# A change to a kernel

A Trainium2 kernel in raw Bass. Each change is traced through the code before it is run; then its result is given, and at the end why.

## The inputs

From the reference program:

~~~python
kernel_name = 'mk_recurrent_d1_jaxref_r8_5a8500'
~~~

The reference program's inputs, by name, type and shape:

~~~text
L0_attn_x: float32 [16, 512, 128]
L0_attn_time_maa_k: float32 [128]
L0_attn_time_maa_v: float32 [128]
L0_attn_time_maa_r: float32 [128]
L0_attn_time_decay: float32 [16]
L0_attn_time_faaaa: float32 [16]
L0_attn_Wr: float32 [128, 128]
L0_attn_br: float32 [128]
L0_attn_Wk: float32 [128, 128]
L0_attn_bk: float32 [128]
L0_attn_Wv: float32 [128, 128]
L0_attn_bv: float32 [128]
L0_attn_Wo: float32 [128, 128]
L0_attn_bo: float32 [128]
L0_ffn_gate_W: float32 [8, 128]
L0_ffn_w1_e: float32 [8, 128, 512]
L0_ffn_w3_e: float32 [8, 128, 512]
L0_ffn_w2_e: float32 [8, 512, 128]
L0_ffn_w1_s: float32 [8, 128, 64]
L0_ffn_w3_s: float32 [8, 128, 64]
L0_ffn_w2_s: float32 [8, 64, 128]
~~~

## The kernel

This version passes the check below. Parts that the changes do not touch are left out, as marked.

~~~python
from contextlib import ExitStack
import numpy as np
import concourse.bass as bass
from concourse import mybir
F32, F16, I32 = mybir.dt.float32, mybir.dt.float16, mybir.dt.int32
ALU = mybir.AluOpType
ACT = mybir.ActivationFunctionType
AX = mybir.AxisListType.X
P = 128
HEADS, HD = 16, 8
Q = 32
CH = P // Q
HPG = Q // HD
SEQ = 512
TPS = SEQ // P
EXPERTS, WIDTH = 8, 512
FC = WIDTH // P
EW = 3 * WIDTH
UNIT = 256
XS = SEQ + 2
SW = 2.0 ** 8
SA = 2.0 ** 8
SS = 2.0 ** 4
SY = 2.0 ** 6
CONST = {}
# ... lines 26 to 52 left out
def build(nc, nb, x, decay, per_head, maa, wT, bias, bias_rows, gateT, w1e, w3e, w2e, w1s, w3s, w2s, const, out):
    NTOK = nb * SEQ
    NT = NTOK // P
    SHARED = NTOK // UNIT
    ROUTED = 2 * NTOK // UNIT + EXPERTS - 1
    NU = SHARED + ROUTED
    NG = nb // 4
    NA = TPS * NG
    TPU = UNIT // P
    NTHR = NTOK // UNIT
    rows_in = nc.dram_tensor("sorted_rows", (ROUTED * UNIT, P), F32, kind="Internal").ap()
    rows_out = nc.dram_tensor("sorted_results", (ROUTED * UNIT, P), F32, kind="Internal").ap()
    ctx = ExitStack()
    with ctx:
        def sb(name, shape, dt=F32):
            return ctx.enter_context(nc.sbuf_tensor(name, shape, dt))
        def carve(*regions):
            left = [[r, 0] for r in regions]
            def take(shape, dt=F32):
                n = int(np.prod(shape[1:]))
                words = n if dt != F16 else n // 2
                for r in left:
                    if r[1] + words <= r[0].shape[1]:
                        v = r[0][:, r[1]:r[1] + words]
                        r[1] += words
                        break
                else:
                    raise ValueError("no room")
                if dt != F32:
                    v = v.bitcast(dt)
                names = "abc"[:len(shape) - 1]
                if len(names) > 1:
                    v = v.rearrange(f"p ({' '.join(names)}) -> p {' '.join(names)}", **dict(zip(names, shape[1:])))
                return v
            return take
        sems, waited = {}, {}
        def sem(name):
            if name not in sems:
                sems[name] = ctx.enter_context(nc.semaphore(name))
            return sems[name]
        def done(instruction, name, n=1):
            instruction.then_inc(sem(name), n)
        def wait(eng, name, n):
            key = (str(eng.engine), name)
            if n > waited.get(key, 0):
                waited[key] = n
                eng.wait_ge(sem(name), n)
        cst = sb("cst", [P, const.shape[1]])
        def C(name):
            at, n = CONST[name]
            return cst[:, at:at + n]
# ... lines 104 to 110 left out
        ffn = sb("ffn", [P, NT, P])
        before = sb("before", [P, P], F16)
# ... lines 113 to 121 left out
        psum = [ctx.enter_context(nc.psum_tensor(f"bank{i}", [P, 512], F32)) for i in range(8)]
        NXB = 3
# ... lines 124 to 127 left out
        take = carve(hidden[:, :])
# ... lines 129 to 132 left out
        NYB = 3
        ybuf = sb("ybuf", [P, NYB, TPU, P])
        take = carve(ffn[:, NT // 2:, :].rearrange("p a b -> p (a b)"))
        lg = take([P, NT, EXPERTS])
        ta = take([P, NT, EXPERTS])
# ... lines 138 to 142 left out
        zsum = sb("zsum", [P, NT])
        gates = [sb(f"gates{k}", [P, NT]) for k in range(2)]
        incl = take([P, EXPERTS, NT])
        posn = take([P, NT, EXPERTS])
# ... lines 147 to 162 left out
        wtmp = early([P, HEADS, Q])
        wk = sb("wk", [P, P])
        wb0 = early([P, Q])
        wb = sb("wb", [P, Q])
# ... lines 167 to 173 left out
        brk = sb("brk", [P, 2])
        brs = sb("brs", [P, 2])
        brm = sb("brm", [P, HPG])
        bro = early([P, 3 * P])
        brh = early([P, 3 * P], F16)
        brl = early([P, 3 * P], F16)
        brw = sb("brw", [P, 3 * P], F16)
        f2 = sb("f2", [P, P], F16)
        f2y = sb("f2y", [P, P], F16)
        slot16 = sb("slot16", [P, HPG])
        take = carve(wwords[:, :], hidden[:, :], rows[:, :, :].rearrange("p a b -> p (a b)"),
                     stage[:, :, :].rearrange("p a b -> p (a b)"))
        rh = take([P, 2, 512], F16)
        rl = take([P, 2, 512], F16)
        rm = take([P, 2, HPG, 512])
        k32 = take([P, 2, 512])
        kt = take([P, 2, 2, P])
        kth = take([P, 2, 4, P], F16)
        ktl = take([P, 2, 4, P], F16)
        vh = take([P, 2, 4, P], F16)
        vl = take([P, 2, 4, P], F16)
        v32 = take([P, 2, 4, P])
        a32 = take([P, 2, 512])
        NUM = 3
        um = take([P, NUM, 512])
# ... lines 199 to 205 left out
        yl = take([P, 2, 512], F16)
        picked = [take([P, 2, 4, P]) for k in range(2)]
        xin = take([P, 2, 4, P])
        mo = take([P, 2, 4, P])
        gt = take([P, 2, 512])
        res = take([P, 2, 512])
# ... lines 212 to 214 left out
        block = ctx.enter_context(nc.Block())
        pe, act, dve, pool, sp = {}, {}, {}, {}, {}
        V, A, T, G = nc.vector, nc.scalar, nc.tensor, nc.gpsimd
        def rep(ap, n):
            return ap.unsqueeze(2).to_broadcast([ap.shape[0], ap.shape[1], n])
        def rep_mid(ap, n):
            return ap.unsqueeze(1).to_broadcast([ap.shape[0], n, ap.shape[1]])
        def sp_start():
            for b in range(nb):
                done(nc.sync.dma_start(rows[:, b * TPS:(b + 1) * TPS, :], x_rows[b]), f"x_in{b}", 16)
                if b == 0:
                    done(nc.sync.dma_start(cst[:, :], const), "const_in", 16)
                    done(nc.sync.dma_start(gate32[:, :], gateT), "gate_in", 16)
                    for dst, src in ((dec, decay), (hdc, per_head), (mx, maa), (w32, wT), (brk, bias)):
                        done(nc.sync.dma_start(dst[:], src), "small_in", 16)
        def expert_of(k):
            return (k - 1) % (EXPERTS + 1)
        def sp_weights(k):
            s, e = k % 2, expert_of(k)
            if k >= 2:
                wait(nc.sync, "w_lo", k - 1)
            w1, w3, w2 = (w1s, w3s, w2s) if e == EXPERTS else (w1e[e], w3e[e], w2e[e])
            for i, w in enumerate((w1, w3, w2)):
                dst = stage[:, s, i * WIDTH:(i + 1) * WIDTH]
                if e == EXPERTS and i < 2:
                    w = w.rearrange("n d f -> d n f")
                    dst = dst.rearrange("p (n f) -> p n f", n=8)
# ... lines 242 to 245 left out
        def sp_zero():
            wait(nc.sync, "zeros", 1)
            n = ROUTED * UNIT
            z = zero_rows
            flat = rows_in.rearrange("(p a) d -> p (a d)", p=P)
            width, at = flat.shape[1], 0
            while at < width:
                k = min(z.shape[1], width - at)
                done(nc.sync.dma_start(flat[:, at:at + k], z[:, 0:k]), "zeroed", 16)
                at += k
# ... lines 256 to 260 left out
            done(V.tensor_copy(before[:, :], C("before")), "tri")
# ... lines 262 to 268 left out
        def pool_prologue():
            for t in (xh, xl):
                for b in range(nb):
                    done(G.memset(t[:, b * XS:b * XS + 2], 0.0), "zero_cols")
        def dve_stats(b):
            wait(V, f"x_in{b}", 16)
            for t in range(b * TPS, (b + 1) * TPS):
                done(V.bn_stats(stats[:, t, :], rows[:, t, :]), "bn")
            wait(V, "bn", (b + 1) * TPS)
            for t in range(b * TPS, (b + 1) * TPS):
                done(V.bn_aggr(mv[:, t, :], stats[:, t, :]), "mv")
            wait(V, "mv", (b + 1) * TPS)
            done(V.tensor_scalar(vare[:, b * TPS:(b + 1) * TPS], mv[:, b * TPS:(b + 1) * TPS, 1], 1e-5, None,
                                 ALU.add), "vare")
        def act_std(b):
            wait(A, "vare", b + 1)
            done(A.activation(std[:, b * TPS:(b + 1) * TPS], vare[:, b * TPS:(b + 1) * TPS], ACT.Sqrt), "std")
        def dve_norm(b):
            wait(V, "std", b + 1)
            done(V.reciprocal(rstd[:, b * TPS:(b + 1) * TPS], std[:, b * TPS:(b + 1) * TPS]), "rstd")
            wait(V, "rstd", b + 1)
            for t in range(b * TPS, (b + 1) * TPS):
                done(V.tensor_scalar(rows[:, t, :], rows[:, t, :], mv[:, t, 0:1], rstd[:, t:t + 1],
                                     ALU.subtract, ALU.mult), "normed")
        def pe_flip(b):
            wait(T, "const_in", 16)
            wait(T, "normed", (b + 1) * TPS)
            if b >= 4:
                wait(T, "x_lo", b - 3)
            for t in range(TPS):
                i = T.transpose(psum[b % 4][:, t * P:(t + 1) * P], rows[:, b * TPS + t, :], C("ident"))
            done(i, "flipped")
        def act_flip(b):
            wait(A, "flipped", b + 1)
            done(A.copy(xh[:, b * XS + 2:(b + 1) * XS], psum[b % 4][:, :]), "x_hi")
        def dve_flip(b):
            wait(V, "x_hi", b + 1)
            done(V.tensor_tensor(xl[:, b * XS + 2:(b + 1) * XS], psum[b % 4][:, :], xh[:, b * XS + 2:(b + 1) * XS],
                                 ALU.subtract), "x_lo")
        def pe_gate(b):
            wait(T, "gate_s", 3)
            wait(T, "x_lo", b + 1)
            for t in range(TPS):
                at = b * XS + 2 + t * P
                o = psum[7][:, (b * TPS + t) * EXPERTS:(b * TPS + t + 1) * EXPERTS]
                T.matmul(o, xh[:, at:at + P], gateh[:, :], start=True, stop=False)
                T.matmul(o, xh[:, at:at + P], gatel[:, :], start=False, stop=False)
                i = T.matmul(o, xl[:, at:at + P], gateh[:, :], start=False, stop=True)
            done(i, "logits")
        def act_split_w(k):
            s, e = k % 2, expert_of(k)
            wait(A, "w_scaled", k + 1)
            done(A.copy(wh[:, e * EW:(e + 1) * EW], stage[:, s, :]), "w_hi")
        def pool_split_w(k):
            s, e = k % 2, expert_of(k)
            wait(G, f"w_in{s}", 48 * (k // 2 + 1))
            done(G.tensor_scalar(stage[:, s, :], stage[:, s, :], SW, None, ALU.mult), "w_scaled")
            wait(G, "w_scaled", k + 1)
            wait(G, "w_hi", k + 1)
            done(G.tensor_tensor(wl[:, e * EW:(e + 1) * EW], stage[:, s, :], wh[:, e * EW:(e + 1) * EW],
                                 ALU.subtract), "w_lo")
        def dve_route():
            n = [0]
            def link(i):
                n[0] += 1
                done(i, "route")
                wait(V, "route", n[0])
# ... lines 336 to 383 left out
            done(V.tensor_scalar(gates[0][:, :], zsum[:, :], 0.5, None, ALU.mult), "gates")
            wait(V, "gates", 1)
            done(V.tensor_tensor(gates[1][:, :], tc_[:, :], gates[0][:, :], ALU.mult), "gates")
        def act_route():
            wait(A, "shifted", 2)
            done(A.activation(ta[:, :, :], ta[:, :, :], ACT.Exp, scale=1.0 / SW), "exps")
            done(A.activation(tc_[:, :], tc_[:, :], ACT.Exp, scale=1.0 / SW), "exps")
        ROUTE_CHOSEN = 1 + 5 * 2 + 1 + 1
        def pe_route():
            wait(T, "tri", 2)
            wait(T, "route", ROUTE_CHOSEN)
            m = chosen[:, :, :].rearrange("p t e -> p (t e)")
            T.matmul(psum[0][:, 0:NT * EXPERTS], before[:, :], m, start=True, stop=True)
            done(T.matmul(psum[1][:, 0:NT * EXPERTS], ones16[:, :], m, start=True, stop=True), "counts")
        def pool_scatter():
            wait(G, "places", 2)
            wait(G, "normed", NT)
            wait(G, "zeroed", 16 * zero_dmas)
            for t in range(NT):
                for k in range(2):
                    done(G.indirect_dma_start(rows_in, bass.IndirectOffsetOnAxis(pos[k][:, t:t + 1], 0),
                                              rows[:, t, :], None), "scattered", 16)
        def routed(v):
            return v >= SHARED
        def sp_sorted(v):
            r = v - SHARED
            wait(nc.sync, "scattered", 16 * 2 * NT)
            if r >= NXB:
                wait(nc.sync, "s_flipped", r - NXB + 1)
            done(nc.sync.dma_start(srows[:, r % NXB, :, :],
                                   rows_in[r * UNIT:(r + 1) * UNIT, :].rearrange("(t p) d -> p t d", p=P)),
                 f"s_in{r % NXB}", 16)
        def pe_sorted(v):
            r = v - SHARED
            wait(T, f"s_in{r % NXB}", 16 * (r // NXB + 1))
            if r == 0:
                wait(T, "route", ROUTE_CHOSEN)
            if r >= 2:
                wait(T, "s_lo", r - 1)
            for t in range(TPU):
                i = T.transpose(psum[6 + r % 2][:, t * P:(t + 1) * P], srows[:, r % NXB, t, :], C("ident"))
            done(i, "s_flipped")
        def act_sorted(v):
            r = v - SHARED
            wait(A, "s_flipped", r + 1)
            if r >= NXB:
                wait(A, "up", 2 * (v - NXB + 1))
            done(A.copy(sxh[:, r % NXB, :], psum[6 + r % 2][:, 0:UNIT]), "s_hi")
        def dve_sorted(v):
            r = v - SHARED
            wait(V, "s_hi", r + 1)
            done(V.tensor_tensor(sxl[:, r % NXB, :], psum[6 + r % 2][:, 0:UNIT], sxh[:, r % NXB, :],
                                 ALU.subtract), "s_lo")
        expert_at = {}
        def weights(v, part, c):
            at = part * WIDTH + c * P
            if not routed(v):
                at += EXPERTS * EW
                return wh[:, at:at + P], wl[:, at:at + P]
            d = bass.ds(expert_at[v] + at, P)
            return wh[:, d], wl[:, d]
# ... lines 445 to 471 left out
        def act_up(v, h):
            i = 2 * v + h
            wait(A, "up", i + 1)
            if i == 0:
                wait(A, "aconst_ready", 1)
            if i >= 2:
                wait(A, "gated", i - 1)
            done(A.activation(sg[:, i % 2, :], psum[2 * (i % 2)][:, :], ACT.Silu, scale=1.0 / SW), "silu")
        def dve_up(v, h):
            i = 2 * v + h
            wait(V, "silu", i + 1)
            if i >= 2:
                wait(V, "gu_lo", i - 1)
            done(V.tensor_tensor(gu[:, i % 2, :], sg[:, i % 2, :], psum[2 * (i % 2) + 1][:, :], ALU.mult), "gated")
        def act_split(v, h):
            i = 2 * v + h
            wait(A, "gated", i + 1)
            if v >= 2:
                wait(A, "down", v - 1)
            done(A.copy(guh[:, v % 2, h * 2 * UNIT:(h + 1) * 2 * UNIT], gu[:, i % 2, :]), "gu_hi")
        def dve_split(v, h):
            i = 2 * v + h
            wait(V, "gu_hi", i + 1)
            s = slice(h * 2 * UNIT, (h + 1) * 2 * UNIT)
            done(V.tensor_tensor(gul[:, v % 2, s], gu[:, i % 2, :], guh[:, v % 2, s], ALU.subtract), "gu_lo")
        def pe_down(v):
            wait(T, "gu_lo", 2 * v + 2)
            if v >= 2:
                wait(T, "y_out", v - 1)
            for c in range(FC):
                a, b = weights(v, 2, c)
# ... lines 503 to 523 left out
        def sp_down(v):
            r = v - SHARED
            if r >= 0:
                wait(nc.sync, "y_out", v + 1)
                done(nc.sync.dma_start(rows_out[r * UNIT:(r + 1) * UNIT, :].rearrange("(t p) d -> p t d", p=P),
                                       ybuf[:, r % NYB, :, :]), f"y_stored{r % NYB}", 16)
        def act_aconst():
            wait(A, "small_in", 80)
            done(A.activation(rate[:, :], dec[:, :], ACT.Exp), "rates")
            done(A.activation(rates[:, :], hdc[:, 0:HEADS], ACT.Exp), "rates")
            wait(A, "rates", 5)
            done(A.activation(wmat[:, :, :], wtmp[:, :, :], ACT.Exp, scale=-1.0), "decays")
            done(A.activation(wk[:, :].rearrange("p (h n) -> p h n", n=HD), rep(rates[:, :], HD), ACT.Exp,
                              scale=C("to_end")), "decays")
            done(A.activation(wb0[:, :], C("step"), ACT.Exp, scale=nrate[:, :]), "decays")
            done(A.activation(ws[:, :], rate[:, :], ACT.Exp, scale=-float(Q)), "decays")
        def dve_aconst():
            n = [0]
            def link(i):
                n[0] += 1
                done(i, "aconst")
                wait(V, "aconst", n[0])
# ... lines 546 to 550 left out
            link(V.tensor_scalar(nrate[:, :], rate[:, :], -1.0, None, ALU.mult))
            done(V.tensor_tensor(wtmp[:, :, :], rep(rates[:, :], Q), rep_mid(C("gap"), HEADS), ALU.mult), "rates")
            wait(V, "decays", 4)
            link(V.tensor_tensor(wmat[:, :, :], wmat[:, :, :], rep_mid(C("later"), HEADS), ALU.mult))
            link(V.tensor_tensor(wtmp[:, :, :], rep(hdc[:, HEADS:2 * HEADS], Q), rep_mid(C("same"), HEADS), ALU.mult))
            link(V.tensor_tensor(wmat[:, :, :], wmat[:, :, :], wtmp[:, :, :], ALU.add))
            link(V.tensor_scalar(wb[:, :], wb0[:, :], SY / SS / SW, None, ALU.mult))
            link(V.tensor_scalar(omx[:, :], mx[:, :], -1.0, 1.0, ALU.mult, ALU.add))
            for i in range(3):
                link(V.tensor_scalar(ws32[:, i, :], w32[:, i, :], omx[:, i:i + 1], SW, ALU.mult, ALU.mult))
                link(V.tensor_scalar(ws32[:, 3 + i, :], w32[:, i, :], mx[:, i:i + 1], SW, ALU.mult, ALU.mult))
            link(V.tensor_scalar(ws32[:, 6, :], w32[:, 3, :], SW, None, ALU.mult))
            link(V.tensor_copy(wph[:, :, :], ws32[:, :, :]))
            link(V.tensor_tensor(wpl[:, :, :], ws32[:, :, :], wph[:, :, :], ALU.subtract))
            link(V.tensor_scalar(brs[:, :], brk[:, :], SW, None, ALU.mult))
            link(V.tensor_scalar(brm[:, :], C("slot"), brs[:, 0:1], None, ALU.mult))
            wait(V, "bias_in", 32)
            link(V.tensor_scalar(bro[0:2, :], bro[0:2, :], SW, None, ALU.mult))
            link(V.tensor_copy(brh[0:2, :], bro[0:2, :]))
            link(V.tensor_tensor(brl[0:2, :], bro[0:2, :], brh[0:2, :], ALU.subtract))
            link(V.memset(brw[:, :], 0.0))
            link(V.tensor_scalar(bro[0:2, :], brh[0:2, :], C("ident")[0:2, 0:1], None, ALU.mult))
            link(V.scalar_tensor_tensor(brw[0:2, :], brl[0:2, :], C("ident")[0:2, 1:2], bro[0:2, :],
                                        ALU.mult, ALU.add))
            link(V.tensor_copy(f2[:, :], C("first2")))
            done(V.tensor_copy(f2y[:, :], C("first2y")), "aconst_ready")
        def dve_state0():
            wait(V, "down", NU)
            done(V.memset(st[:, :, :, :], 0.0), "ready")
        def sp_bias():
            for i in range(2):
                done(nc.sync.dma_start(bro[i:i + 1, :], bias_rows), "bias_in", 16)
        def where(u):
            return u // NG, u % NG
        def cols(t, g, shift):
            def of(tt):
                v = t[:, 4 * g * XS:4 * (g + 1) * XS].rearrange("p (b s) -> p b s", s=XS)
                return v[:, :, 2 + tt * P - shift:2 + (tt + 1) * P - shift]
            return of
        KV, PR, PK, PO = (0, 1), 2, 3, 4
        proj_order = []
        def prow(u, k):
            return proj_order.index((u, k))
        def wait_left(eng, n):
            u, k = proj_order[n]
            if k == PK:
                wait(eng, "k32", u + 1)
            else:
                wait(eng, "proj_free", sum(kk != PK for _, kk in proj_order[:n + 1]))
        def pe_proj(u, k):
            tt, g = where(u)
            n = prow(u, k)
            o = psum[n % 2]
            if n >= 2:
                wait_left(T, n - 2)
            if u == 0 and k == 0:
                wait(T, "ready", 1)
                wait(T, "zero_cols", 2 * nb)
                wait(T, "aconst_ready", 1)
            if k not in KV:
                i = 0
                for shift in range(2):
                    mh, ml = cols(xh, g, shift)(tt), cols(xl, g, shift)(tt)
                    wsl = 3 * shift + k - PR
                    for a, m in ((wph, mh), (wph, ml), (wpl, mh)):
                        j = T.matmul(o[:, :], a[:, wsl, :], m, start=(i == 0), stop=(i == 5))
                        i += 1
            else:
                for s in range(2):
                    b = 2 * k + s
                    oo = o[:, s * 256:(s + 1) * 256]
                    T.matmul(oo, f2[:, :], brw[:, 0:256], start=True, stop=False)
                    i = 0
                    for shift in range(2):
                        ch, cl = cols(xh, g, shift)(tt)[:, b, :], cols(xl, g, shift)(tt)[:, b, :]
                        for a, m in ((ch, wph), (ch, wpl), (cl, wph)):
                            j = T.matmul(oo, a, m[:, 3 * shift + 1:3 * shift + 3, :].rearrange("p a d -> p (a d)"),
                                         start=False, stop=(i == 5))
                            i += 1
            done(j, "proj")
        def act_proj(u, k):
            n, s = prow(u, k), u % 2
            o = psum[n % 2]
            wait(A, "proj", n + 1)
            if u >= 2:
                wait(A, "av", 16 * (u - 1))
                wait(A, "inter", 4 * (u - 1))
            if k in KV:
                wait(A, "kdec", 2 * u + k + 1)
                v3 = o[:, :].rearrange("p (s c) -> p s c", s=2)
                done(A.copy(vh[:, s, 2 * k:2 * k + 2, :], v3[:, :, P:2 * P]), "proj_hi")
                done(A.copy(v32[:, s, 2 * k:2 * k + 2, :], v3[:, :, P:2 * P]), "v32")
                done(A.copy(kth[:, s, 2 * k:2 * k + 2, :], kt[:, k, :, :]), "kt_hi")
            elif k == PR:
                done(A.activation(rh[:, s, :], o[:, :], ACT.Identity, bias=brs[:, 0:1]), "proj_hi")
                for q in range(HPG):
                    done(A.activation(rm[:, s, q, :], o[:, :], ACT.Identity, bias=brm[:, q:q + 1],
                                      scale=C("slot")[:, q:q + 1]), "rmask")
            else:
                done(A.activation(k32[:, s, :], o[:, :], ACT.Identity, bias=brs[:, 1:2]), "k32")
        def dve_proj1(u, k):
            n = prow(u, k)
            if k in KV:
                wait(V, "proj", n + 1)
                if u >= 1:
                    wait(V, "kt_lo", 2 * u + k - 1)
                v3 = psum[n % 2][:, :].rearrange("p (s c) -> p s c", s=2)
                done(V.tensor_tensor(kt[:, k, :, :], v3[:, :, 0:P], rep_mid(wk[:, :], 2), ALU.mult), "kdec")
        def dve_proj2(u, k):
            n, s = prow(u, k), u % 2
            o = psum[n % 2]
            if k in KV:
                wait(V, "proj_hi", 3 * u + k + 1)
                b = slice(2 * k, 2 * k + 2)
                v3 = o[:, :].rearrange("p (s c) -> p s c", s=2)
                wait(V, "v32", 2 * u + k + 1)
                done(V.tensor_tensor(vl[:, s, b, :], v3[:, :, P:2 * P], vh[:, s, b, :], ALU.subtract),
                     "proj_free")
                wait(V, "kt_hi", 2 * u + k + 1)
                done(V.tensor_tensor(ktl[:, s, b, :], kt[:, k, :, :], kth[:, s, b, :], ALU.subtract),
                     "kt_lo")
            elif k == PR:
                wait(V, "proj_hi", 3 * u + k + 1)
                wait(V, "rmask", 4 * (u + 1))
                done(V.scalar_tensor_tensor(rl[:, s, :], o[:, :], brs[:, 0:1], rh[:, s, :],
                                            ALU.add, ALU.subtract), "proj_free")
        def of_step(j):
            return j // 4, j % 4, j // 4 % NG
        def last_step(j):
            u, c, _ = of_step(j)
            return j - 1 if c else 4 * (u - NG) + 3
        def version(j):
            u, c, _ = of_step(j)
            return (4 * where(u)[0] + c) % 2
        def pe_inter(j):
            u, c, g = of_step(j)
            if c == 0 and u >= 1:
                wait(T, "yint", u)
            wait(T, "state_lo", j + 1)
            wait_left(T, prow(u, PR))
            for b in range(4):
                o = psum[7][:, b * P + c * Q:b * P + (c + 1) * Q]
                S = slice(b * P, (b + 1) * P)
                R = slice(b * P + c * Q, b * P + (c + 1) * Q)
                T.matmul(o, sh[:, j % 2, S], rh[:, u % 2, R], start=True, stop=False)
                T.matmul(o, sh[:, j % 2, S], rl[:, u % 2, R], start=False, stop=False)
                k = T.matmul(o, sl[:, j % 2, S], rh[:, u % 2, R], start=False, stop=True)
            done(k, "inter")
        def pe_update(j):
            u, c, g = of_step(j)
            wait(T, "kt_lo", 2 * u + 2)
            if j >= 1:
                wait(T, "um", j)
            R = slice(c * Q, (c + 1) * Q)
            for b in range(4):
                o = psum[6][:, b * P:(b + 1) * P]
                T.matmul(o, kth[R, u % 2, b, :], vh[R, u % 2, b, :], start=True, stop=False)
                T.matmul(o, kth[R, u % 2, b, :], vl[R, u % 2, b, :], start=False, stop=False)
                k = T.matmul(o, ktl[R, u % 2, b, :], vh[R, u % 2, b, :], start=False, stop=True)
            done(k, "upd")
        def dve_update(j):
            wait(V, "upd", j + 1)
            if j >= NUM:
                wait(V, "state", j - NUM + 1)
            done(V.tensor_tensor(um[:, j % NUM, :].rearrange("p (b d) -> p b d", b=4),
                                 psum[6][:, :].rearrange("p (b d) -> p b d", b=4),
                                 rep_mid(C("head"), 4), ALU.mult), "um")
        def dve_state(j):
            u, c, g = of_step(j)
            wait(V, "um", j + 1)
            if last_step(j) >= 0:
                wait(V, "state", last_step(j) + 1)
                wait(V, "state_lo", last_step(j) + 1)
            a = version(j)
            done(V.scalar_tensor_tensor(st[:, g, 1 - a, :], st[:, g, a, :], ws[:, 0:1], um[:, j % NUM, :],
                                        ALU.mult, ALU.add), "state")
        def act_state(j):
            u, c, g = of_step(j)
            if last_step(j) >= 0:
                wait(A, "state", last_step(j) + 1)
            else:
                wait(A, "ready", 1)
            if j >= 2:
                wait(A, "inter", j - 1)
            done(A.copy(sh[:, j % 2, :], st[:, g, version(j), :]), "state_hi")
        def pool_state(j):
            u, c, g = of_step(j)
            wait(G, "state_hi", j + 1)
            done(G.tensor_tensor(sl[:, j % 2, :], st[:, g, version(j), :], sh[:, j % 2, :], ALU.subtract),
                 "state_lo")
        def pe_local_av(u, b):
# ... lines 742 to 744 left out
            for g in range(CH):
                if u < NA:
                    if g == 0:
                        wait(T, "rmask", 4 * (u + 1))
                        wait(T, "k32", u + 1)
                        if i >= 2:
                            wait(T, "a_dec", i - 1)
                    R = slice(g * Q, (g + 1) * Q)
                    wait(T, "local", 4 * i + g)
                    for c in range(CH):
                        X = slice(b * P + c * Q, b * P + (c + 1) * Q)
# ... lines 756 to 758 left out
                if n >= 0:
# ... lines 760 to 764 left out
                    R = slice(c * Q, (c + 1) * Q)
                    wait(T, "av", 4 * n + c)
                    for m in range(CH):
                        M, N = slice(m * Q, (m + 1) * Q), slice(m * P, (m + 1) * P)
# ... lines 769 to 771 left out
        def dve_local(u, b):
            i = 4 * u + b
            wait(V, "local", 4 * (i + 1))
            if i >= 2:
                wait(V, "av", 4 * (i - 1))
            done(V.tensor_tensor(a32[:, i % 2, :], psum[2 + i % 2][:, :],
                                 wmat[:, :, :].rearrange("p h i -> p (h i)"), ALU.mult), "a_dec")
        def act_av(u, b):
            i = 4 * u + b
            wait(A, "av", 4 * (i + 1))
            if u >= 2:
                wait(A, "y32", u - 1)
            y4 = psum[4 + i % 2][:, :].rearrange("p (c q i) -> p c q i", c=CH, q=HPG)
            done(A.mul(yacc[:, u % 2, b, :].rearrange("p (c i) -> p c i", c=CH), y4[:, :, 0, :],
                       C("slot_y")[:, 0:1]), "ysel0")
# ... lines 787 to 796 left out
        def dve_join1(u):
            s = u % 2
            wait(V, "inter", 4 * (u + 1))
            done(V.tensor_tensor(yint[:, s, :].rearrange("p (a i) -> p a i", i=Q),
                                 psum[7][:, :].rearrange("p (a i) -> p a i", i=Q),
                                 rep_mid(wb[:, :], 16), ALU.mult), "yint")
        def dve_join2(u):
            s = u % 2
            wait(V, "yint", u + 1)
            wait(V, "ysel", 12 * (u + 1))
            if u >= 2:
                wait(V, "y_lo", u - 1)
            done(V.tensor_tensor(y32[:, s, :], yint[:, s, :], yacc[:, s, :, :].rearrange("p b d -> p (b d)"),
                                 ALU.add), "y32")
        def act_join(u):
            s = u % 2
            wait(A, "y32", u + 1)
            if u >= 2:
                wait(A, "proj", prow(u - 2, PO) + 1)
            done(A.copy(yh[:, s, :], y32[:, s, :]), "y_hi")
        def dve_join3(u):
            s = u % 2
            wait(V, "y_hi", u + 1)
            done(V.tensor_tensor(yl[:, s, :], y32[:, s, :], yh[:, s, :], ALU.subtract), "y_lo")
        def pe_out(u):
            s, n = u % 2, prow(u, PO)
            wait(T, "y_lo", u + 1)
            wait_left(T, n - 2)
            for b in range(4):
                o = psum[n % 2][:, b * P:(b + 1) * P]
                D = slice(b * P, (b + 1) * P)
                T.matmul(o, f2y[:, :], brw[:, 2 * P:3 * P], start=True, stop=False)
                T.matmul(o, yh[:, s, D], wph[:, 6, :], start=False, stop=False)
                T.matmul(o, yh[:, s, D], wpl[:, 6, :], start=False, stop=False)
                k = T.matmul(o, yl[:, s, D], wph[:, 6, :], start=False, stop=True)
            done(k, "proj")
        def tile(u, b):
            tt, g = where(u)
            return (4 * g + b) * TPS + tt
        def sp_fetch(u):
            tt, g = where(u)
            wait(nc.sync, "down", NU)
            if u >= 2:
                wait(nc.sync, "res", u - 1)
            done(nc.sync.dma_start(xin[:, u % 2, :, :], x_unit[g, tt]), f"x_again{u % 2}", 16)
        def pool_fetch(u, b):
            if u == 0 and b == 0:
                wait(G, "down", NU)
                for i in range(NYB):
                    wait(G, f"y_stored{i}", 16 * len(range(i, ROUTED, NYB)))
            if u >= 2:
                wait(G, "moe", 4 * (u - 1))
            t = tile(u, b)
            for k in range(2):
                done(G.indirect_dma_start(picked[k][:, u % 2, b, :], None, rows_out,
                                          bass.IndirectOffsetOnAxis(pos[k][:, t:t + 1], 0)),
                     f"picked{u % 2}", 16)
        def pool_moe(u):
            s = u % 2
            tt, g = where(u)
            wait(G, f"picked{s}", 16 * 8 * (u // 2 + 1))
            wait(G, "y_out", SHARED)
            wait(G, "gates", 2)
            of = lambda a: a[:, 4 * g * TPS:4 * (g + 1) * TPS]
            share = of(ffn).rearrange("p (b t) d -> p b t d", t=TPS)[:, :, tt, :]
            for k in range(2):
                gate = of(gates[k]).rearrange("p (b t) -> p b t", t=TPS)[:, :, tt]
                if k == 1 and u >= 2:
                    wait(G, "moe_silu", u - 1)
                done(G.tensor_tensor(picked[k][:, s, :, :], picked[k][:, s, :, :], rep(gate, P), ALU.mult), "moe")
            wait(G, "moe", 4 * u + 1)
            done(G.tensor_tensor(mo[:, s, :, :], picked[0][:, s, :, :], share, ALU.add), "moe")
            wait(G, "moe", 4 * u + 3)
            done(G.tensor_tensor(mo[:, s, :, :], mo[:, s, :, :], picked[1][:, s, :, :], ALU.add), "moe")
        def act_moe(u):
            s = u % 2
            wait(A, "moe", 4 * (u + 1))
            if u >= 2:
                wait(A, "res", u - 1)
            done(A.activation(gt[:, s, :], mo[:, s, :, :].rearrange("p b d -> p (b d)"), ACT.Silu), "moe_silu")
        def dve_end(u):
            s, n = u % 2, prow(u, PO)
            wait(V, "proj", n + 1)
            wait(V, "moe_silu", u + 1)
            if u >= 2:
                wait(V, f"stored{s}", 16 * (u // 2))
            done(V.scalar_tensor_tensor(res[:, s, :], psum[n % 2][:, :], 1.0 / SY / SW, gt[:, s, :],
                                        ALU.mult, ALU.mult), "proj_free")
            wait_left(V, n)
            wait(V, f"x_again{s}", 16 * (u // 2 + 1))
            done(V.tensor_tensor(res[:, s, :], res[:, s, :], xin[:, s, :, :].rearrange("p b d -> p (b d)"),
                                 ALU.add), "res")
        def sp_end(u):
            tt, g = where(u)
            wait(nc.sync, "res", u + 1)
            done(nc.sync.dma_start(out_unit[g, tt], res[:, u % 2, :].rearrange("p (b d) -> p b d", b=4)),
                 f"stored{u % 2}", 16)
        stages = {
            "start": dict(sp=sp_start, dve=dve_prologue, pool=pool_prologue),
            "bias": dict(sp=sp_bias),
            "weights_in": dict(sp=sp_weights),
            "zero": dict(sp=sp_zero),
            "stats": dict(dve=dve_stats, act=act_std),
            "norm": dict(dve=dve_norm),
            "flip": dict(pe=pe_flip, act=act_flip),
            "flip2": dict(dve=dve_flip),
            "gate": dict(pe=pe_gate),
            "split_w": dict(act=act_split_w, pool=pool_split_w),
            "route": dict(dve=dve_route, act=act_route, pe=pe_route, pool=pool_scatter),
            "aconst": dict(act=act_aconst, dve=dve_aconst),
            "sorted_in": dict(sp=sp_sorted),
            "sorted": dict(pe=pe_sorted, act=act_sorted, dve=dve_sorted),
            "up": dict(pe=pe_up, act=act_up, dve=dve_up),
            "split": dict(act=act_split, dve=dve_split),
            "down": dict(pe=pe_down, act=act_down, sp=sp_down),
            "state0": dict(dve=dve_state0),
            "proj": dict(pe=pe_proj, act=act_proj, dve=dve_proj1),
            "proj2": dict(dve=dve_proj2),
            "inter": dict(pe=pe_inter),
            "update": dict(pe=pe_update, dve=dve_update),
            "state": dict(dve=dve_state),
            "state_parts": dict(act=act_state, pool=pool_state),
            "products": dict(pe=pe_local_av),
            "local": dict(dve=dve_local),
            "av": dict(act=act_av, dve=dve_av),
            "join_state": dict(dve=dve_join1),
            "join": dict(dve=dve_join2, act=act_join),
            "join2": dict(dve=dve_join3),
            "out": dict(pe=pe_out),
            "x_again": dict(sp=sp_fetch),
            "fetch": dict(pool=pool_fetch),
            "moe": dict(pool=pool_moe, act=act_moe),
            "end": dict(dve=dve_end, sp=sp_end),
        }
        plan = [("start",), ("bias",), ("weights_in", 0), ("weights_in", 1), ("zero",)]
        split = 0
        for b in range(nb + 2):
            if b < nb:
                plan.append(("stats", b))
            if 1 <= b <= nb:
                plan += [("norm", b - 1), ("flip", b - 1)]
            if b >= 2:
                plan += [("flip2", b - 2), ("gate", b - 2)]
            if (b >= nb // 2 or b >= 6) and split <= EXPERTS:
                plan.append(("split_w", split))
                if split + 2 <= EXPERTS:
                    plan.append(("weights_in", split + 2))
                split += 1
        for k in range(split, EXPERTS + 1):
            plan.append(("split_w", k))
            if k + 2 <= EXPERTS:
                plan.append(("weights_in", k + 2))
        plan.append(("route",))
        plan.append(("aconst",))
        for v in range(NU + 1):
            if v < NU:
                if routed(v):
                    for w in range(v + 2, v + 3) if v > SHARED else range(v, v + 3):
                        if w < NU:
                            plan.append(("sorted_in", w))
                    for w in range(v + 1, v + 2) if v > SHARED else range(v, v + 2):
                        if w < NU:
                            plan.append(("sorted", w))
                for h in range(2):
                    plan += [("up", v, h), ("split", v, h)]
            if v > 0:
                plan.append(("down", v - 1))
        def proj(u, k):
            proj_order.append((u, k))
            return ("proj", u, k)
        plan += [("state0",), ("x_again", 0)]
        for k in range(4):
            plan += [proj(0, k), ("proj2", 0, k)]
        plan += [("state_parts", 0), ("update", 0), ("update", 1)]
        NJ = 4 * NA
        for u in range(NA + 1):
            for i in range(4 if u < NA else 3):
                j = 4 * u + i
                more = u + 1 < NA
                if u < NA:
                    plan += [("inter", j), ("state", j)]
                    if i == 3:
                        plan.append(("join_state", u))
                    if j + 1 < NJ:
                        plan.append(("state_parts", j + 1))
                    if more:
                        plan.append(proj(u + 1, i))
                    if j + 2 < NJ:
                        plan.append(("update", j + 2))
                    if more and i == 0:
                        plan.append(("x_again", u + 1))
                    plan.append(("fetch", u, i))
                if i == 2 and u > 0:
                    proj_order.append((u - 1, PO))
                    plan.append(("out", u - 1))
                if u < NA or i == 0:
                    plan.append(("products", u, i))
                if u < NA:
                    plan.append(("local", u, i))
                if more:
                    plan.append(("proj2", u + 1, i))
                if i == 2 and u > 0:
                    plan.append(("end", u - 1))
                last = (u, i - 1) if i else (u - 1, 3)
                if 0 <= last[0] < NA:
                    plan.append(("av", *last))
                if i == 0 and u > 0:
                    plan.append(("join", u - 1))
                if i == 1 and u > 0:
                    plan += [("join2", u - 1), ("moe", u - 1)]
        def run(kind):
            for name, *args in plan:
                if kind in stages[name]:
                    stages[name][kind](*args)
        @block.sync
        def _(e):
            run("sp")
            for s in range(2):
                e.wait_ge(sem(f"stored{s}"), 16 * len(range(s, NA, 2)))
        @block.gpsimd
        def _(e):
            run("pool")
        @block.scalar
        def _(e):
            run("act")
        @block.vector
        def _(e):
            run("dve")
        @block.tensor
        def _(e):
            run("pe")
def kernel(**inputs):
    import concourse.bacc as bacc
    from concourse.bass_utils import run_bass_kernel_spmd
    a = {k[3:]: np.asarray(v) for k, v in inputs.items()}
    x = np.ascontiguousarray(a["attn_x"])
    nb = x.shape[0]
    arrays = {
        "x": x,
# ... lines 1036 to 1038 left out
        "wT": np.stack([a["attn_Wr"].T, a["attn_Wk"].T, a["attn_Wv"].T, a["attn_Wo"].T], 1),
        "bias": np.stack([a["attn_br"], a["attn_bk"]], 1),
        "bias_rows": np.concatenate([a["attn_bk"], a["attn_bv"], a["attn_bo"]])[None, :],
        "gateT": a["ffn_gate_W"].T,
# ... lines 1043 to 1048 left out
    aps = {k: nc.dram_tensor(k, v.shape, mybir.dt.from_np(v.dtype), kind="ExternalInput").ap()
           for k, v in arrays.items()}
    out = nc.dram_tensor("out", x.shape, F32, kind="ExternalOutput").ap()
    build(nc, nb, *[aps[k] for k in arrays], out)
    return run_bass_kernel_spmd(nc, [arrays], core_ids=[0]).results[0]["out"]
~~~

## The check

Each version is built for the chip and then run in the instruction-level simulator with its race detector on. The run must end, and the outputs must be finite and agree with the reference within bounds. A version can fail by a data race, a semaphore race, a deadlock, NaN or inf, wrong values, a read of memory that it has not written, or a refusal by the build. The simulator fills memory that was never written with NaN and refuses most reads of bytes that still belong to an earlier tile.

## Change 1, to the kernel above

~~~diff
--- before.py
+++ after.py
@@ -183,6 +183,7 @@
         slot16 = sb("slot16", [P, HPG])
         take = carve(wwords[:, :], hidden[:, :], rows[:, :, :].rearrange("p a b -> p (a b)"),
                      stage[:, :, :].rearrange("p a b -> p (a b)"))
+        r32 = take([P, 2, 512])
         rh = take([P, 2, 512], F16)
         rl = take([P, 2, 512], F16)
         rm = take([P, 2, HPG, 512])
@@ -587,16 +588,16 @@
                 v = t[:, 4 * g * XS:4 * (g + 1) * XS].rearrange("p (b s) -> p b s", s=XS)
                 return v[:, :, 2 + tt * P - shift:2 + (tt + 1) * P - shift]
             return of
-        KV, PR, PK, PO = (0, 1), 2, 3, 4
+        PR, KV, PK, PO = 0, (1, 2), 3, 4
         proj_order = []
         def prow(u, k):
             return proj_order.index((u, k))
         def wait_left(eng, n):
             u, k = proj_order[n]
-            if k == PK:
-                wait(eng, "k32", u + 1)
+            if k in (PR, PK):
+                wait(eng, "r32" if k == PR else "k32", u + 1)
             else:
-                wait(eng, "proj_free", sum(kk != PK for _, kk in proj_order[:n + 1]))
+                wait(eng, "proj_free", sum(kk not in (PR, PK) for _, kk in proj_order[:n + 1]))
         def pe_proj(u, k):
             tt, g = where(u)
             n = prow(u, k)
@@ -611,13 +612,13 @@
                 i = 0
                 for shift in range(2):
                     mh, ml = cols(xh, g, shift)(tt), cols(xl, g, shift)(tt)
-                    wsl = 3 * shift + k - PR
+                    wsl = 3 * shift + (k == PK)
                     for a, m in ((wph, mh), (wph, ml), (wpl, mh)):
                         j = T.matmul(o[:, :], a[:, wsl, :], m, start=(i == 0), stop=(i == 5))
                         i += 1
             else:
                 for s in range(2):
-                    b = 2 * k + s
+                    b = 2 * KV.index(k) + s
                     oo = o[:, s * 256:(s + 1) * 256]
                     T.matmul(oo, f2[:, :], brw[:, 0:256], start=True, stop=False)
                     i = 0
@@ -633,47 +634,54 @@
             o = psum[n % 2]
             wait(A, "proj", n + 1)
             if u >= 2:
-                wait(A, "av", 16 * (u - 1))
+                wait(A, "local", 16 * (u - 1))
                 wait(A, "inter", 4 * (u - 1))
+                if k in KV:
+                    wait(A, "av", 16 * (u - 1))
             if k in KV:
-                wait(A, "kdec", 2 * u + k + 1)
+                i = KV.index(k)
+                wait(A, "kdec", 2 * u + i + 1)
                 v3 = o[:, :].rearrange("p (s c) -> p s c", s=2)
-                done(A.copy(vh[:, s, 2 * k:2 * k + 2, :], v3[:, :, P:2 * P]), "proj_hi")
-                done(A.copy(v32[:, s, 2 * k:2 * k + 2, :], v3[:, :, P:2 * P]), "v32")
-                done(A.copy(kth[:, s, 2 * k:2 * k + 2, :], kt[:, k, :, :]), "kt_hi")
+                done(A.copy(vh[:, s, 2 * i:2 * i + 2, :], v3[:, :, P:2 * P]), "v_hi")
+                done(A.copy(v32[:, s, 2 * i:2 * i + 2, :], v3[:, :, P:2 * P]), "v32")
+                done(A.copy(kth[:, s, 2 * i:2 * i + 2, :], kt[:, i, :, :]), "kt_hi")
             elif k == PR:
-                done(A.activation(rh[:, s, :], o[:, :], ACT.Identity, bias=brs[:, 0:1]), "proj_hi")
-                for q in range(HPG):
-                    done(A.activation(rm[:, s, q, :], o[:, :], ACT.Identity, bias=brm[:, q:q + 1],
-                                      scale=C("slot")[:, q:q + 1]), "rmask")
+                if u >= 2:
+                    wait(A, "r_lo", u - 1)
+                done(A.activation(r32[:, s, :], o[:, :], ACT.Identity, bias=brs[:, 0:1]), "r32")
+                wait(A, "r32", u + 1)
+                done(A.copy(rh[:, s, :], r32[:, s, :]), "r_hi")
             else:
                 done(A.activation(k32[:, s, :], o[:, :], ACT.Identity, bias=brs[:, 1:2]), "k32")
+        def act_mask(u, q):
+            s = u % 2
+            done(A.mul(rm[:, s, q, :], r32[:, s, :], C("slot")[:, q:q + 1]), "rmask")
         def dve_proj1(u, k):
             n = prow(u, k)
             if k in KV:
+                i = KV.index(k)
                 wait(V, "proj", n + 1)
                 if u >= 1:
-                    wait(V, "kt_lo", 2 * u + k - 1)
+                    wait(V, "kt_lo", 2 * u + i - 1)
                 v3 = psum[n % 2][:, :].rearrange("p (s c) -> p s c", s=2)
-                done(V.tensor_tensor(kt[:, k, :, :], v3[:, :, 0:P], rep_mid(wk[:, :], 2), ALU.mult), "kdec")
+                done(V.tensor_tensor(kt[:, i, :, :], v3[:, :, 0:P], rep_mid(wk[:, :], 2), ALU.mult), "kdec")
         def dve_proj2(u, k):
             n, s = prow(u, k), u % 2
             o = psum[n % 2]
             if k in KV:
-                wait(V, "proj_hi", 3 * u + k + 1)
-                b = slice(2 * k, 2 * k + 2)
+                i = KV.index(k)
+                b = slice(2 * i, 2 * i + 2)
                 v3 = o[:, :].rearrange("p (s c) -> p s c", s=2)
-                wait(V, "v32", 2 * u + k + 1)
+                wait(V, "v_hi", 2 * u + i + 1)
+                wait(V, "v32", 2 * u + i + 1)
                 done(V.tensor_tensor(vl[:, s, b, :], v3[:, :, P:2 * P], vh[:, s, b, :], ALU.subtract),
                      "proj_free")
-                wait(V, "kt_hi", 2 * u + k + 1)
-                done(V.tensor_tensor(ktl[:, s, b, :], kt[:, k, :, :], kth[:, s, b, :], ALU.subtract),
+                wait(V, "kt_hi", 2 * u + i + 1)
+                done(V.tensor_tensor(ktl[:, s, b, :], kt[:, i, :, :], kth[:, s, b, :], ALU.subtract),
                      "kt_lo")
             elif k == PR:
-                wait(V, "proj_hi", 3 * u + k + 1)
-                wait(V, "rmask", 4 * (u + 1))
-                done(V.scalar_tensor_tensor(rl[:, s, :], o[:, :], brs[:, 0:1], rh[:, s, :],
-                                            ALU.add, ALU.subtract), "proj_free")
+                wait(V, "r_hi", u + 1)
+                done(V.tensor_tensor(rl[:, s, :], r32[:, s, :], rh[:, s, :], ALU.subtract), "r_lo")
         def of_step(j):
             return j // 4, j % 4, j // 4 % NG
         def last_step(j):
@@ -687,7 +695,7 @@
             if c == 0 and u >= 1:
                 wait(T, "yint", u)
             wait(T, "state_lo", j + 1)
-            wait_left(T, prow(u, PR))
+            wait(T, "r_lo", u + 1)
             for b in range(4):
                 o = psum[7][:, b * P + c * Q:b * P + (c + 1) * Q]
                 S = slice(b * P, (b + 1) * P)
@@ -851,23 +859,31 @@
                 done(G.indirect_dma_start(picked[k][:, u % 2, b, :], None, rows_out,
                                           bass.IndirectOffsetOnAxis(pos[k][:, t:t + 1], 0)),
                      f"picked{u % 2}", 16)
-        def pool_moe(u):
+        def pool_moe(u, part):
             s = u % 2
             tt, g = where(u)
-            wait(G, f"picked{s}", 16 * 8 * (u // 2 + 1))
-            wait(G, "y_out", SHARED)
-            wait(G, "gates", 2)
-            of = lambda a: a[:, 4 * g * TPS:4 * (g + 1) * TPS]
-            share = of(ffn).rearrange("p (b t) d -> p b t d", t=TPS)[:, :, tt, :]
-            for k in range(2):
-                gate = of(gates[k]).rearrange("p (b t) -> p b t", t=TPS)[:, :, tt]
-                if k == 1 and u >= 2:
+            def of_unit(a):
+                v = a[:, 4 * g * TPS:4 * (g + 1) * TPS]
+                if len(a.shape) == 2:
+                    return v.rearrange("p (b t) -> p b t", t=TPS)[:, :, tt]
+                return v.rearrange("p (b t) d -> p b t d", t=TPS)[:, :, tt, :]
+            p0, p1, m = picked[0][:, s, :, :], picked[1][:, s, :, :], mo[:, s, :, :]
+            if part == 0:
+                wait(G, f"picked{s}", 16 * 8 * (u // 2 + 1))
+                wait(G, "y_out", SHARED)
+                wait(G, "gates", 2)
+                i = G.tensor_tensor(p0, p0, rep(of_unit(gates[0]), P), ALU.mult)
+            elif part == 1:
+                i = G.tensor_tensor(p1, p1, rep(of_unit(gates[1]), P), ALU.mult)
+            elif part == 2:
+                if u >= 2:
                     wait(G, "moe_silu", u - 1)
-                done(G.tensor_tensor(picked[k][:, s, :, :], picked[k][:, s, :, :], rep(gate, P), ALU.mult), "moe")
-            wait(G, "moe", 4 * u + 1)
-            done(G.tensor_tensor(mo[:, s, :, :], picked[0][:, s, :, :], share, ALU.add), "moe")
-            wait(G, "moe", 4 * u + 3)
-            done(G.tensor_tensor(mo[:, s, :, :], mo[:, s, :, :], picked[1][:, s, :, :], ALU.add), "moe")
+                wait(G, "moe", 4 * u + 1)
+                i = G.tensor_tensor(m, p0, of_unit(ffn), ALU.add)
+            else:
+                wait(G, "moe", 4 * u + 3)
+                i = G.tensor_tensor(m, m, p1, ALU.add)
+            done(i, "moe")
         def act_moe(u):
             s = u % 2
             wait(A, "moe", 4 * (u + 1))
@@ -912,6 +928,7 @@
             "state0": dict(dve=dve_state0),
             "proj": dict(pe=pe_proj, act=act_proj, dve=dve_proj1),
             "proj2": dict(dve=dve_proj2),
+            "mask": dict(act=act_mask),
             "inter": dict(pe=pe_inter),
             "update": dict(pe=pe_update, dve=dve_update),
             "state": dict(dve=dve_state),
@@ -925,7 +942,8 @@
             "out": dict(pe=pe_out),
             "x_again": dict(sp=sp_fetch),
             "fetch": dict(pool=pool_fetch),
-            "moe": dict(pool=pool_moe, act=act_moe),
+            "moe": dict(pool=pool_moe),
+            "gating": dict(act=act_moe),
             "end": dict(dve=dve_end, sp=sp_end),
         }
         plan = [("start",), ("bias",), ("weights_in", 0), ("weights_in", 1), ("zero",)]
@@ -966,44 +984,45 @@
             return ("proj", u, k)
         plan += [("state0",), ("x_again", 0)]
         for k in range(4):
-            plan += [proj(0, k), ("proj2", 0, k)]
+            plan += [proj(0, k), ("proj2", 0, k), ("mask", 0, k)]
         plan += [("state_parts", 0), ("update", 0), ("update", 1)]
+        plan += [("fetch", 0, b) for b in range(4)]
         NJ = 4 * NA
         for u in range(NA + 1):
             for i in range(4 if u < NA else 3):
                 j = 4 * u + i
-                more = u + 1 < NA
-                if u < NA:
+                now, more = u < NA, u + 1 < NA
+                if now:
                     plan += [("inter", j), ("state", j)]
                     if i == 3:
                         plan.append(("join_state", u))
                     if j + 1 < NJ:
                         plan.append(("state_parts", j + 1))
-                    if more:
-                        plan.append(proj(u + 1, i))
-                    if j + 2 < NJ:
-                        plan.append(("update", j + 2))
-                    if more and i == 0:
+                    plan.append(("moe", u, i))
+                if more:
+                    plan += [proj(u + 1, i), ("fetch", u + 1, i)]
+                    if i == 0:
                         plan.append(("x_again", u + 1))
-                    plan.append(("fetch", u, i))
                 if i == 2 and u > 0:
                     proj_order.append((u - 1, PO))
                     plan.append(("out", u - 1))
-                if u < NA or i == 0:
+                if now or i == 0:
                     plan.append(("products", u, i))
-                if u < NA:
+                if now and j + 2 < NJ:
+                    plan.append(("update", j + 2))
+                if now:
                     plan.append(("local", u, i))
                 if more:
-                    plan.append(("proj2", u + 1, i))
+                    plan += [("proj2", u + 1, i), ("mask", u + 1, i)]
                 if i == 2 and u > 0:
                     plan.append(("end", u - 1))
                 last = (u, i - 1) if i else (u - 1, 3)
                 if 0 <= last[0] < NA:
                     plan.append(("av", *last))
                 if i == 0 and u > 0:
-                    plan.append(("join", u - 1))
+                    plan += [("join", u - 1), ("gating", u - 1)]
                 if i == 1 and u > 0:
-                    plan += [("join2", u - 1), ("moe", u - 1)]
+                    plan.append(("join2", u - 1))
         def run(kind):
             for name, *args in plan:
                 if kind in stages[name]:
~~~

### Trace

1. The diff, hunk by hunk.
- `r32 = take([P, 2, 512])`: 1024 words per partition, first in the late carve; later carve buffers shift.
- `PR, KV, PK, PO = 0, (1, 2), 3, 4`: R is projected first, then the two KV halves, then K. `wait_left` uses `r32` for PR and leaves PR out of the `proj_free` count.
- `pe_proj`: `wsl` and `b` are re-indexed; banks 0 and 1.
- `act_proj`, `act_mask`, `dve_proj1`, `dve_proj2`: `proj_hi` is split into `v_hi` and `r_hi`; `rm` is made from `r32` by `act_mask`; `rl` comes from `r32` under the new `r_lo`.
- `pe_inter` waits on `r_lo`.
- `pool_moe` is split into four parts; ACT's half becomes the stage `gating`.
- Plan: `fetch` runs one unit ahead, `moe` is spread over four steps, `mask` is added, `update` moves behind `products`.

2. Space. `r32` adds 4 KiB per partition to a carve over four regions. The sizes of `wwords`, `hidden` and `stage` and several takes are left out, so the total cannot be formed, and no finding is drawn from it.

3. Weight indices. Formerly PR gave 2-2=0 and PK gave 3-2=1. Now `(k == PK)` gives 0 and 1. For KV, `KV.index(k)` gives 0 and 1, so `b` is 0..3 as before. The first-projection guard `if u == 0 and k == 0` now belongs to PR, which `proj(0, 0)` indeed emits first.

4. Does R keep its bank until every reader is done? ACT's `A.activation(r32[:, s, :], o[:, :], ...)` is now its only PSUM reader; masks and `rl` read `r32`. The wait on `r32` at u+1 therefore suffices for reuse.

5. Can `r32` be overwritten early? Writer u shares a slot with u-2. DVE's read is covered by `wait(A, "r_lo", u - 1)`. The four masks of u-2 increment `rmask`, PE waits `rmask` 4(u-1) before its local products, and ACT waits `local` 16(u-1). That chain also protects `rm`. `rh` and `rl` are protected by `inter` 4(u-1), and DVE reaches `rl` only after `r_hi`. `act_mask` reads after `wait(A, "r32", u + 1)`. Numerically slot*(o+b) equals slot*o + slot*b, given `brm` as written. No fault here.

6. Does `proj_free` still count in order? In a middle unit `proj_order` gets (u+1,0), (u+1,1), (u+1,2), (u-1,PO), (u+1,3). DVE increments at `proj2(u+1,1)`, `proj2(u+1,2)`, `end(u-1)`. The order matches.

7. Pool. `moe(0,0)` waits `picked0` at 128; the eight DMAs of `fetch(0, 0..3)` are issued earlier. `fetch(u+1, i)` waits `moe` 4u, satisfied by the previous loop's four parts. Part 2 writes `mo` after `moe_silu` u-1, increment u-1 being `gating(u-2)`, which sits in loop u-1 at i=0 and needs `moe` 4(u-1), complete in loop u-2. Parts 2 and 3 keep the 4u+1 and 4u+3 waits that order them after the parts whose results they read. This portion holds together.

8. `update` against the new KV positions. `pe_update(j)` says `wait(T, "kt_lo", 2 * u + 2)`, with u the unit of step j, so both KV halves of that unit must have passed DVE's `proj2`. The loop schedules `update` for j+2: at i=2 of loop u the step is 4u+4, the first of unit u+1. Question: are both halves of unit u+1 finished on DVE by then?

9. First trips by hand, with NA = 4*NG.
- Prologue: `proj2(0,1)` and `proj2(0,2)` give `kt_lo` = 2. `update(0)` and `update(1)` need 2, which is met.
- u=0, i=0: `proj(1,0)` is R. `update(2)` needs 2. `proj2(1,0)` gives `r_lo`, not `kt_lo`.
- u=0, i=1: `proj(1,1)` is KV half 0. `update(3)` needs 2. `proj2(1,1)` raises `kt_lo` to 3.
- u=0, i=2: `proj(1,2)` is KV half 1. `update(4)` is of unit 1 and needs 2*1+2 = 4. `kt_lo` is 3.

10. Who makes the fourth increment? Only `dve_proj2(1, 2)`, at its `ktl` subtraction. In the i=2 plan the DVE sees `("update", 4)`, then `("local", 0, 2)`, then `("proj2", 1, 2)`. `run("dve")` follows the plan literally.

11. Does DVE block at `update(4)`? `dve_update(4)` starts with `wait(V, "upd", 5)`. Previous waits on `upd` reached 4 at most, so `waited` does not drop it. `upd` is incremented only by `pe_update`; the fifth comes at the end of `pe_update(4)`, which PE holds at `kt_lo` >= 4. Thus PE waits for DVE's `proj2(1,2)`, and DVE, in front of that stage, waits for PE's `upd` 5. Could PE or DVE pass over the wait? Each engine has one instruction stream; the Trainium skill describes VectorE's queue as strict FIFO, and TensorE's reordering as an LDWEIGHTS pull-ahead with MATMULs in program order. Neither moves a later DVE stage ahead of a wait.

12. Why the earlier version had no such cycle: KV stood at positions 0 and 1, so at i=2 both `proj2` of unit 1 already lay behind DVE and `kt_lo` was 4. The new numbering puts the second half at position 2, and `update` remains ahead of that `proj2`.

13. Does anything else stop it first? `out` is absent at u=0. `products(0,2)` needs `rmask` 4 and `k32` 1, both from the prologue; its other waits are left out in part. The cyclic pair does not depend on those lines, and a further wait there cannot release it.

14. Weighing. Buffer reuse, indices, counts and the Pool split trace clean; the carve total stays open. The cycle between `pe_update(4)` and `dve_update(4)` occurs on every schedule, in loop u=0 at i=2. The forecast is a deadlock.

Verdict before the run: it deadlocks (chance of passing: 3 in 100).

### Result

The version deadlocked.

~~~text
DeadlockException: Deadlock detected!
simulate(): machine quiescent with 11 timeline(s) still parked — deadlock:
  Core 0: DVE waits for PE, PE waits for DVE.
  Core 0: DVE is stuck at I-5355 (TensorTensor, kernel.py:723): upd (Sem200) is 4 and must be >= 5. PE I-23847 (Matmult, kernel.py:717) would add 1, but comes 12 instructions after I-23835, where PE is stuck; 59 more instructions would add to it.
  Core 0: PE is stuck at I-23835 (EventSemaphore, just before kernel.py:715): kt_lo (Sem199) is 3 and must be >= 4. DVE I-5363 (TensorTensor, kernel.py:680) would add 1, but comes 5 instructions after I-5355, where DVE is stuck; 28 more instructions would add to it.
  Core 0: SP is stuck at I-403 (DMACopy, kernel.py:849): res (Sem137) is 0 and must be >= 1. DVE I-5453 (TensorTensor, kernel.py:903) would add 1, but comes 56 instructions after I-5355, where DVE is stuck; 15 more instructions would add to it.
  Core 0: PL is stuck at I-988 (TensorTensor, kernel.py:747): state_hi (Sem145) is 5 and must be >= 6. ACT I-2971 (TensorCopy, kernel.p
~~~

## Trying a fix

Steps 9 to 11 found this: `upd` is 4 where DVE needs 5, `kt_lo` is 3 where PE needs 4, each increment behind the other's wait. The message is cut inside Pool's entry. The plan must put `update` behind `proj2`; that keeps the new projection order.

~~~diff
--- before.py
+++ after.py
@@ -1009,10 +1009,10 @@
                 if now or i == 0:
                     plan.append(("products", u, i))
-                if now and j + 2 < NJ:
-                    plan.append(("update", j + 2))
                 if now:
                     plan.append(("local", u, i))
                 if more:
                     plan += [("proj2", u + 1, i), ("mask", u + 1, i)]
+                if now and j + 2 < NJ:
+                    plan.append(("update", j + 2))
                 if i == 2 and u > 0:
                     plan.append(("end", u - 1))
~~~

DVE now issues `proj2(1, 2)` before `update(4)`, so `kt_lo` reaches 4 and PE can raise `upd` to 5. PE's own order is unchanged, since `local`, `proj2` and `mask` hold no PE work. `um` of step j+2 is still written before the next loop step, and the `proj_free` order stays. The remaining risk is a race or a wrong value that the deadlock hid, perhaps around left-out lines of `products` and `av`. Chance of passing: 88 in 100.

The patched version passed the check.

The pass confirms the forecast: with `update` behind `proj2` the run ends and shows no race or wrong value; the patched version was not run on a chip. It cures the fault and keeps the new projection order. Of the loop's four positions only i=2 needed the move. At i=0, 1 and 3 it gives up DVE's chance to fill `um` before its `local` and `proj2` work, though the `kt_lo` count is already met there.

## Why change 1 failed

An engine may wait only for an increment that can come without work placed later in its own stream. The code gives this rule, through its waits and stage order. Before the change, KV at positions 0 and 1 kept it. The Trainium skill's TensorE page makes VectorE strict FIFO and keeps MATMULs in program order, so a chip would hang too (not run).

The trace in hindsight. Steps 8 to 11 decided it, and they hold: the message confirms their counts.

Step 2 left the carve total open; the failing version built and ran to the deadlock, so space did not stop it. Step 13 rests partly on left-out lines of `pe_local_av`; the message shows PE parked at `kt_lo`, past those products. The reuse, count and Pool checks of steps 4 to 7 are not contradicted: the patched version keeps those lines unchanged and passes.

To carry over. When stages are renumbered or moved inside a shared plan, recount for each wait which stage gives the last needed increment, and check that its engine does not meet, earlier in its own stream, a wait that only work behind the held wait can satisfy, directly or through other engines.
